# A change to a kernel

A Trainium2 kernel in raw Bass. Each change is traced through the code before it is run; then its result is given, and at the end why.

## The inputs

From the reference program:

~~~python
kernel_name = 'mk_prb_d2_jaxref_r8_d3ea71'
~~~

The reference program's inputs, by name, type and shape:

~~~text
L0_attn_x: float32 [8, 512, 128]
L0_attn_Wqkv: float32 [384, 128]
L0_attn_bqkv: float32 [384]
L0_attn_Wout: float32 [128, 128]
L0_attn_bout: float32 [128]
L0_attn_gamma: float32 [128]
L0_attn_beta: float32 [128]
L0_ffn_gate_w: float32 [8, 128]
L0_ffn_gate_up_w: float32 [8, 1024, 128]
L0_ffn_down_w: float32 [8, 128, 512]
L1_attn_Wz: float32 [2, 128, 128]
L1_attn_bz: float32 [2, 128]
L1_attn_Wh: float32 [2, 128, 128]
L1_attn_bh: float32 [2, 128]
L1_ffn_Wp: float32 [128, 128]
L1_ffn_sim_matrix: float32 [8, 128]
L1_ffn_temperature: float32 []
L1_ffn_W1: float32 [8, 128, 512]
L1_ffn_b1: float32 [8, 512]
L1_ffn_W2: float32 [8, 512, 128]
L1_ffn_b2: float32 [8, 128]
~~~

## The kernel

This version passes the check below. Parts that the changes do not touch are left out, as marked.

~~~python
import concourse.bass as bass
from concourse import mybir
from concourse.alu_op_type import AluOpType as ALU
from contextlib import ExitStack
P = 128
B, S, D = 8, 512, 128
NT = B * S // P
TPS = S // P
H, HE = 16, 8
E, F = 8, 512
FC = F // P
NBLK = 2 * NT + E
ROW = D + 2
TAG, WGT = D, D + 1
FEAT_EPS = 1e-4
LN_EPS = 1e-5
NORM_EPS = 1e-12
LOADS = 4
TPL = NT // LOADS
NXG, NXT, NYB = 8, 3, 4
NEXP = 8
BIG = 3.0e38
EARLY, SHARE = 3, 4
FEAT_POOL = 12
O_FROM = 8
ROUTE_STEPS = 60
class Chain:
    def __init__(self, engine, sem):
        self.engine, self.sem, self.n = engine, sem, 0
    def add(self, ins):
        ins.then_inc(self.sem, 1)
        self.n += 1
    def wait(self):
        self.engine.wait_ge(self.sem, self.n)
    def link(self, ins):
        self.add(ins)
        self.wait()
def after(engine, sem, n):
    if n > 0:
        engine.wait_ge(sem, n)
def build(nc, x_d, wqkv_d, bqkv_d, wout_d, bout_d, gamma_d, beta_d, gatew_d, gu_d, dw_d,
          wz_d, bz_d, wh_d, bh_d, wp_d, sim_d, temp_d, w1_d, b1_d, w2_d, b2_d, list0_d, list1_d, res_d, out_d):
    fp32, bf16 = mybir.dt.float32, mybir.dt.bfloat16
    i32, u32 = mybir.dt.int32, mybir.dt.uint32
    ACT = mybir.ActivationFunctionType
    AX = mybir.AxisListType
    ctx = ExitStack()
    with ctx:
        def sb(name, shape, dt=fp32):
            return ctx.enter_context(nc.sbuf_tensor(name, shape, dt))
        def sem(name):
            return ctx.enter_context(nc.semaphore(name))
        def sems(name, n=2):
            return [sem(f"{name}{k}") for k in range(n)]
        x = sb("x", [P, NT * D])
        xn = sb("xn", [P, NT * ROW])
        xnT = sb("xnT", [P, NT * P])
        attn_o = xnT
        gu = sb("gu", [P, E * 2 * F])
        dw = sb("dw", [P, E * FC * D])
        y = [gu[:, k * NT * D:(k + 1) * NT * D] for k in range(2)]
        big = sb("big", [P, 3 * NT * D])
        w1 = big[:, 0:E * F]
        w2 = big[:, E * F:2 * E * F]
        b1b = big[:, 2 * E * F:3 * E * F]
        b2b = sb("b2b", [P, E * D])
        scr = sb("scr", [P, 6144])
        qTb = sb("qTb", [P, 2 * S])
        tmp = sb("tmp", [P, 2048])
        ident = sb("ident", [P, P])
        ones = sb("ones", [P, NT * E])
        tri = sb("tri", [P, P])
        smask = sb("smask", [P, P + H])
        upper16 = sb("upper16", [P, P], bf16)
        ones16 = sb("ones16", [P, P], bf16)
        rev = sb("rev", [P, E])
        blk_start = sb("blk_start", [1, NBLK])
        wqkv = sb("wqkv", [P, 3 * D])
        wout = sb("wout", [P, D])
        gatew = sb("gatew", [P, E])
        wz = sb("wz", [P, 2 * D])
        wh = sb("wh", [P, 2 * D])
        wps = sb("wps", [P, D + E])
        wpT = sb("wpT", [P, D])
        bzh = sb("bzh", [P, 4])
        bzh2 = sb("bzh2", [P, 4])
        bqkvb = sb("bqkvb", [P, 3 * D])
        boutr = sb("boutr", [1, D])
        gammab = sb("gammab", [P, D])
        betab = sb("betab", [P, D])
        tempb = sb("tempb", [P, 1])
        rtemp = sb("rtemp", [P, 1])
        sim = sb("sim", [E, D])
        simn = sb("simn", [E, 4])
        simT = sb("simT", [P, E])
        state = sb("state", [P, (TPS - 1) * (P + H)])
        st = sb("st", [P, NT * 6])
        sto = sb("sto", [P, NBLK * E])
        ln = sb("ln", [P, 8 * NT])
        lg = sb("lg", [P, NT * E])
        rs = [sb(f"rs{k}", [P, NT]) for k in range(8)]
        r9 = sb("r9", [P, E + 1])
        r8 = [sb(f"r8_{k}", [P, E]) for k in range(5)]
        r8i = [sb(f"r8i_{k}", [P, E], i32) for k in range(2)]
        m16 = sb("m16", [P, NT * E], bf16)
        wgt = [sb(f"wgt{k}", [P, NT]) for k in range(2)]
        dst = [[sb(f"dst{l}_{k}", [P, NT], u32) for k in range(2)] for l in range(2)]
        bexf = sb("bexf", [1, NBLK])
        bex = [sb(f"bex{l}", [1, NBLK], i32) for l in range(2)]
        def part(a, at, size, n):
            return [a[:, at + k * size:at + (k + 1) * size] for k in range(n)]
        rt = part(tmp, 0, NT * E, 8)
        NEX = 4
        QKV_BANKS = (2, 6)
        ex = part(scr, 0, S, NEX)
        kvx = part(scr, 0, 1024, 2) + [tmp[:, 1024:2048]]
        pr = part(scr, 2048, 1024, 2)
        red = part(scr, 4096, S, 2)
        att = scr[:, 5120:5632]
        aT = scr[:, 5632:6144]
        kq = tmp[:, 0:S]
        dred, rden = part(lg, 0, TPS * H, 2)
        qT = part(qTb, 0, S, 2)
        stt = part(state, 0, P + H, TPS - 1)
        fa = part(scr, 0, F, 2)
        fh = part(scr, 1024, F, 2)
        hT = part(scr, 2048, F, 2)
        xg = part(scr, 3072, ROW, NXG)
        xgT = part(scr, 3072 + NXG * ROW, P, NXT)
        yb = part(scr, 3072 + NXG * ROW + NXT * P, D, NYB)
        sq = part(scr, 0, S, 2)
        ga, gz, gs, gh1, gh2 = (part(scr, 1024 * k, S, 2) for k in range(5))
        def col(a, k):
            return a.rearrange("p (t r) -> p t r", r=ROW)[:, :, k]
        NG = gu.shape[1] // ROW
        FILL = [(gu[:, 0:NG * ROW], 0, NG), (dw[:, 0:(NBLK - NG) * ROW], NG, NBLK - NG)]
        ps = ctx.enter_context(nc.psum_tensor("ps", [P, 8 * 512], fp32))
        bank = part(ps, 0, 512, 8)
        x_in = sems("x_in", LOADS)
        small_in, gu_in, dw_in, w2_in = sem("small_in"), sem("gu_in"), sem("dw_in"), sem("w2_in")
        list_filled = sems("list_filled")
        pool_step, dve_step = sem("pool_step"), sem("dve_step")
        consts_ready, fill_ready = sem("consts_ready"), sem("fill_ready")
        var_ready, sqrt_ready = sem("var_ready"), sem("sqrt_ready")
        rstd_ready = sem("rstd_ready")
        xn_dve, xn_act = sem("xn_dve"), sem("xn_act")
        xT_psum, xT_ready, scored = sem("xT_psum"), sem("xT_ready"), sem("scored")
        proj_psum, proj_ready, proj_read = sem("proj_psum"), sem("proj_ready"), sem("proj_read")
        gap_ready, gap_exp, picks_ready = sem("gap_ready"), sem("gap_exp"), sem("picks_ready")
        weights_ready = sem("weights_ready")
        ranks_psum, dest_ready, blocks_ready = sem("ranks_psum"), sem("dest_ready"), sem("blocks_ready")
        feat_max, feat_dve = sem("feat_max"), sem("feat_dve")
        norms_ready, sim_sq, sim_root = sem("norms_ready"), sem("sim_sq"), sem("sim_root")
        listed = sems("listed", 4)
        simn_ready, simT_psum, simT_ready = sem("simn_ready"), sem("simT_psum"), sem("simT_ready")
        qkv_psum, qkv_biased, feat_exp, feat_ready = sem("qkv_psum"), sem("qkv_biased"), sem("feat_exp"), sem("feat_ready")
        kvx_ready, kvx_pool = sem("kvx_ready"), sem("kvx_pool")
        tri_psum, ksum_psum, prod_ready = sem("tri_psum"), sem("ksum_psum"), sem("prod_ready")
        kq_ready, state_psum, state_ready = sem("kq_ready"), sem("state_psum"), sem("state_ready")
        inter_psum, sums_ready, att_ready = sem("inter_psum"), sem("sums_ready"), sem("att_ready")
        qT_psum, qT_ready, aT_psum, aT_ready = sem("qT_psum"), sem("qT_ready"), sem("aT_psum"), sem("aT_ready")
        o_psum, o_ready = sem("o_psum"), sem("o_ready")
        o_normed, attn_added = sem("o_normed"), sem("attn_added")
        xg_in = sems("xg_in", NXG)
        xgT_psum, xgT_ready = sem("xgT_psum"), sem("xgT_ready")
        gate_psum, up_psum, act_ready, pre_ready = sem("gate_psum"), sem("up_psum"), sem("act_ready"), sem("pre_ready")
        h_ready, hT_psum, hT_ready = sem("h_ready"), sem("hT_psum"), sem("hT_ready")
        y_psum, y_ready = sem("y_psum"), sem("y_ready")
        y_out = sems("y_out", NYB)
        y_in = [sems(f"y_in{l}_", LOADS) for l in range(2)]
        y_summed, x_added = sem("y_summed"), sem("x_added")
        gru_psum, gru_act, gru_scan = sem("gru_psum"), sem("gru_act"), sem("gru_scan")
        gruT_psum, gruT_added = sem("gruT_psum"), sem("gruT_added")
        out_ready, stored = sem("out_ready"), sem("stored")
        block = ctx.enter_context(nc.Block())
        SMALL = [(wqkv, wqkv_d), (wout, wout_d), (gatew, gatew_d), (wz, wz_d), (wh, wh_d), (wps[:, 0:D], wp_d),
                 (boutr, bout_d), (bzh[:, 0:2], bz_d), (bzh[:, 2:4], bh_d), (sim, sim_d)]
        BCAST = [(bqkvb, bqkv_d), (gammab, gamma_d), (betab, beta_d), (tempb, temp_d), (b2b, b2_d)]
        NSMALL = 16 * (len(SMALL) + len(BCAST))
        x_rows = x_d.rearrange("b (c p) d -> p (b c) d", p=P)
        out_rows = out_d.rearrange("b (c p) d -> p (b c) d", p=P)
        res_rows = res_d[0:2 * NT * P, :].rearrange("(t p) d -> p t d", p=P)
        lists = [list0_d, list1_d]
        def group(a, k, n=TPL):
            return a[:, k * n * D:(k + 1) * n * D].rearrange("p (t d) -> p t d", d=D)
        def heads(a, n=HE):
            return a.rearrange("p (h c) -> p h c", c=n)
        def qkv(t, k):
            return big[:, (3 * t + k) * D:(3 * t + k + 1) * D]
        def by_pool(t):
            return t >= EARLY and t % SHARE != SHARE - 1
        def outers(t):
            return sum(by_pool(i) == by_pool(t) for i in range(t + 1))
        def outer(engine, t):
            after(engine, tri_psum, t - 2)
            return engine.tensor_tensor(out=kvx[t % 3].rearrange("p (h f e) -> p h f e", h=H, f=HE),
                                        in0=heads(qkv(t, 2)).unsqueeze(3).to_broadcast([P, H, HE, HE]),
                                        in1=heads(qkv(t, 1)).unsqueeze(2).to_broadcast([P, H, HE, HE]), op=ALU.mult)
        order = [(0, 0), (0, 1)]
        for g in range(B):
            order.append((1, g))
            if g + 2 < B:
                order.append((0, g + 2))
        @block.sync
        def _(sp):
            for k in range(LOADS):
                sp.dma_start(group(x, k), x_rows[:, k * TPL:(k + 1) * TPL, :]).then_inc(x_in[k], 16)
            sp.wait_ge(small_in, NSMALL)
            sp.wait_ge(fill_ready, len(FILL))
            for l in range(2):
                for src, c0, n in FILL:
                    sp.dma_start(lists[l].rearrange("(p c) r -> p (c r)", p=P)[:, c0 * ROW:(c0 + n) * ROW], src)\
                        .then_inc(list_filled[l], 16)
            for l in range(2):
                sp.wait_ge(list_filled[l], 16 * len(FILL))
            sp.dma_start(gu[:], gu_d).then_inc(gu_in, 16)
            sp.dma_start(dw[:], dw_d).then_inc(dw_in, 16)
            def load_blocks(l):
                for k in range(2):
                    sp.wait_ge(listed[2 * l + k], 16 * NT)
                for b in range(NBLK):
                    n = l * NBLK + b
                    if b >= NXG:
                        sp.wait_ge(y_out[(n - NXG) % NYB], 16 * ((n - NXG) // NYB + 1))
# ... lines 225 to 231 left out
            def load_results(l):
                n = (l + 1) * NBLK
                for s in range(NYB):
                    sp.wait_ge(y_out[s], 16 * n // NYB)
                if l == 0:
                    sp.wait_ge(y_psum, n)
                else:
                    sp.wait_ge(x_added, LOADS)
                for k in range(LOADS):
                    for p in range(2):
                        sp.dma_start(group(y[p], k), res_rows[:, p * NT + k * TPL:p * NT + (k + 1) * TPL, :])\
                            .then_inc(y_in[l][k], 16)
# ... lines 244 to 254 left out
        def _(pool):
# ... lines 256 to 263 left out
            def select(t, pattern, base, mult, op, value):
                c.add(pool.affine_select(out=t, in_=t, compare_op=op, fill=value, base=base, pattern=pattern,
                                         channel_multiplier=mult))
# ... lines 267 to 281 left out
            def tag(l, k):
                if 2 * l + k:
                    pool.wait_ge(listed[2 * l + k - 1], 16 * NT)
                c.link(pool.iota(col(xn[:].bitcast(i32), TAG), [[P, NT]], base=k * NT * P, channel_multiplier=1))
                if k == 0:
                    pool.wait_ge(weights_ready, l + 1)
                c.link(pool.tensor_copy(col(xn[:], WGT), wgt[k][:]))
            def scatter(l, i):
                k, t = i // NT, i % NT
                if t == 0:
                    tag(l, k)
                if i == 0:
                    pool.wait_ge(dest_ready, l + 1)
                    pool.wait_ge(xn_dve, (l + 1) * NT // 2)
                    pool.wait_ge(xn_act, (l + 1) * NT // 2)
                    pool.wait_ge(list_filled[l], 16 * len(FILL))
                pool.indirect_dma_start(lists[l], bass.IndirectOffsetOnAxis(ap=dst[l][k][:, t:t + 1], axis=0),
                                        xn[:, t * ROW:(t + 1) * ROW], None).then_inc(listed[2 * l + k], 16)
            def put_result(n):
                pool.wait_ge(y_ready, n + 1)
                pool.indirect_dma_start(res_d, bass.IndirectOffsetOnAxis(ap=xg[n % NXG][:, TAG:TAG + 1].bitcast(u32), axis=0),
                                        yb[n % NYB], None).then_inc(y_out[n % NYB], 16)
            for u in range(FEAT_POOL):
                qk = big[:, 2 * u * 3 * D:(2 * u + 2) * 3 * D].rearrange("p (t c) -> p t c", t=2)[:, :, 0:2 * D]
                pool.wait_ge(feat_max, u + 1)
                c.link(pool.tensor_scalar(ex[u % NEX], ex[u % NEX], 1.0, None, ALU.min))
                pool.tensor_tensor(out=qk, in0=ex[u % NEX].rearrange("p (t c) -> p t c", t=2), in1=qk, op=ALU.add)\
                    .then_inc(feat_ready, 1)
            pool.wait_ge(feat_ready, FEAT_POOL)
            pool.wait_ge(feat_dve, NT // 2 - FEAT_POOL)
            pool.wait_ge(blocks_ready, 1)
            for t in range(NT):
# ... lines 314 to 330 left out
            def sum_results(l):
                for k in range(LOADS):
                    pool.wait_ge(y_in[l][k], 32)
                    pool.tensor_tensor(out=group(y[0], k), in0=group(y[0], k), in1=group(y[1], k), op=ALU.add)\
                        .then_inc(y_summed, 1)
# ... lines 336 to 342 left out
        def _(pe):
# ... lines 344 to 346 left out
            def cols(j, n=P):
                return slice(j * n, (j + 1) * n)
            def to_channels(l):
                for g in range(B + 1):
                    if g < B:
                        n = l * B + g
                        pe.wait_ge(xn_dve, (n + 1) * TPS // 2)
                        pe.wait_ge(xn_act, (n + 1) * TPS // 2)
                        after(pe, xT_ready, n - 1)
                        for j in range(TPS):
                            t = g * TPS + j
# ... lines 358 to 361 left out
            def to_qkv(u):
                after(pe, qkv_biased, u - 1)
                for k in range(2):
                    t = 2 * u + k
                    ins = mm(bank[QKV_BANKS[u % 2] + k][:, 0:3 * D], xnT[:, cols(t)], wqkv[:], start=True, stop=True)
                ins.then_inc(qkv_psum, 1)
            for g in to_channels(0):
                pe.wait_ge(xT_ready, g + 1)
                for j in range(TPS):
                    t = g * TPS + j
                    ins = mm(bank[4][:, cols(t, E)], xnT[:, cols(t)], gatew[:], start=True, stop=True)
                ins.then_inc(scored, 1)
                to_qkv(g)
            def ranks(l):
                pe.wait_ge(picks_ready, l + 1)
                mm(bank[5][:, 0:256], upper16[:], m16[:], start=True, stop=True)
                mm(bank[5][:, 256:512], ones16[:], m16[:], start=True, stop=True).then_inc(ranks_psum, 1)
            for u in range(B, NT // 2):
                if u == B + 4:
                    ranks(0)
                to_qkv(u)
            pe.wait_ge(simn_ready, 1)
            xpose(bank[0][:, 0:E], sim[:], ident[0:E, 0:E])
            xpose(bank[0][:, P:2 * P], wps[:, 0:D], ident[:]).then_inc(simT_psum, 1)
            pe.wait_ge(simT_ready, 1)
            mm(bank[0][:, 0:E], wpT[:], simT[:], start=True, stop=True).then_inc(simT_psum, 1)
            pe.wait_ge(simT_ready, 2)
            def running(t):
                pair = 2 * (t % 2)
                if by_pool(t):
                    pe.wait_ge(kvx_pool, outers(t))
                else:
                    pe.wait_ge(kvx_ready, outers(t))
                after(pe, prod_ready, t - 1)
                mm(bank[pair], tri[:], kvx[t % 3][:, 0:512], start=True, stop=True)
                mm(bank[pair + 1], tri[:], kvx[t % 3][:, 512:1024], start=True, stop=True).then_inc(tri_psum, 1)
            def ksums(t):
                if t % TPS == 0:
                    after(pe, kq_ready, t // TPS)
                mm(bank[6][:, cols(t % TPS)], tri[:], qkv(t, 1), start=True, stop=True).then_inc(ksum_psum, 1)
            def update(t):
                g, j = t // TPS, t % TPS
                after(pe, state_ready, g * (TPS - 1) + j)
                mm(bank[5][:, 0:P], qkv(t, 1), qkv(t, 2), start=(j == 0), stop=True, skip_group_check=True)
                mm(bank[5][:, P:P + H], qkv(t, 1), ones[:, 0:H], start=False, stop=True,
                   skip_group_check=True).then_inc(state_psum, 1)
            def across(g):
                pe.wait_ge(state_ready, (g + 1) * (TPS - 1))
                pe.wait_ge(qT_ready, g + 1)
                after(pe, sums_ready, g)
                for j in range(1, TPS):
                    lhs = qT[g % 2][:, cols(j)]
                    mm(bank[7][:, cols(j)], lhs, stt[j - 1][:, 0:P], start=True, stop=True)
                    ins = mm(bank[7][:, cols(j, H)], lhs, stt[j - 1][:, P:P + H], start=True, stop=True)
                ins.then_inc(inter_psum, 1)
            def xpose_out(g):
                pe.wait_ge(att_ready, g + 1)
                pe.wait_ge(qT_ready, g + 1)
                for j in range(TPS):
                    ins = xpose(bank[4][:, cols(j)], att[:, cols(j)], ident[:])
                ins.then_inc(aT_psum, 1)
            def project(g):
                pe.wait_ge(aT_ready, g + 1)
                for j in range(TPS):
                    mm(bank[4][:, cols(j)], ones[0:1, 0:P], boutr[:], start=True, stop=False)
                    ins = mm(bank[4][:, cols(j)], aT[:, cols(j)], wout[:], start=False, stop=True)
                ins.then_inc(o_psum, 1)
            def xpose_q(g):
                if g:
                    pe.wait_ge(o_ready, g)
                else:
                    pe.wait_ge(picks_ready, 1)
                for j in range(TPS):
                    ins = xpose(bank[4][:, cols(j)], qkv(g * TPS + j, 0), ident[:])
                ins.then_inc(qT_psum, 1)
            for g in range(B):
                t = g * TPS
                running(t)
                if g:
                    across(g - 1)
                else:
                    pe.wait_ge(dest_ready, 1)
                update(t)
                ksums(t)
                running(t + 1)
                update(t + 1)
                ksums(t + 1)
                if g:
                    xpose_out(g - 1)
                running(t + 2)
                update(t + 2)
                ksums(t + 2)
                if g:
                    project(g - 1)
                running(t + 3)
                xpose_q(g)
                ksums(t + 3)
            across(B - 1)
            def ffn(l):
                wa, wb, wid = (gu, dw[:], 2 * F) if l == 0 else (w1, w2, F)
                first = l * NBLK
                def load_xpose(n):
                    pe.wait_ge(xg_in[n % NXG], 16 * (n // NXG + 1))
                    after(pe, xgT_ready, n)
                    xpose(bank[6][:, cols(n % NXT)], xg[n % NXG][:, 0:D], ident[:]).then_inc(xgT_psum, 1)
                def expert(n):
                    return pe.value_load(bex[l][0:1, n - first:n - first + 1], min_val=0, max_val=E - 1)
                def up(n, e):
                    pe.wait_ge(xgT_ready, n + 1)
                    after(pe, pre_ready if l else act_ready, n - first - 1)
                    mm(bank[n % 2], xgT[n % NXT], wa[:, bass.ds(e * wid, F)], start=True, stop=True).then_inc(gate_psum, 1)
                    if l == 0:
                        after(pe, h_ready, n - 1)
                        mm(bank[2 + n % 2], xgT[n % NXT], wa[:, bass.ds(e * wid + F, F)], start=True, stop=True)\
                            .then_inc(up_psum, 1)
                def down(n, e):
                    pe.wait_ge(hT_ready, n + 1)
                    after(pe, y_ready, n)
                    for fc in range(FC):
                        ins = mm(bank[7][:, cols(n % 2)], hT[n % 2][:, cols(fc)],
                                 wb[:, bass.ds(e * FC * D + fc * D, D)], start=(fc == 0), stop=(fc == FC - 1))
                    ins.then_inc(y_psum, 1)
                def xpose_h(n):
                    pe.wait_ge(h_ready, n + 1)
                    after(pe, hT_ready, n)
                    for fc in range(FC):
                        ins = xpose(bank[5][:, cols(fc)], fh[n % 2][:, cols(fc)], ident[:])
                    ins.then_inc(hT_psum, 1)
                pe.wait_ge(blocks_ready, l + 1)
                load_xpose(first)
                load_xpose(first + 1)
                e = {0: expert(first)}
                for b in range(NBLK + 2):
                    n = first + b
                    if b < NBLK:
                        up(n, e[b])
                    if b + 2 < NBLK:
                        load_xpose(n + 2)
                    if l == 0 and b == 0:
                        xpose_out(B - 1)
                        pe.wait_ge(state_ready, B * (TPS - 1))
                    if l == 0 and b == 2:
                        pe.wait_ge(sums_ready, B)
                    if b >= 2:
                        down(n - 2, e.pop(b - 2))
                    if 1 <= b <= NBLK:
                        xpose_h(n - 1)
                    if l == 0 and b == 1:
                        project(B - 1)
                    if b + 1 < NBLK:
                        e[b + 1] = expert(n + 1)
            pe.wait_ge(gu_in, 16)
            pe.wait_ge(dw_in, 16)
            pe.wait_ge(kq_ready, B)
            ffn(0)
            for g in to_channels(1):
                pe.wait_ge(xT_ready, B + g + 1)
                after(pe, proj_ready, g - 1)
                for j in range(TPS):
                    at = (2 + 2 * (g % 2)) * 512 + j * 256
                    ins = mm(ps[:, at:at + D + E], xnT[:, cols(g * TPS + j)], wps[:], start=True, stop=True)
                ins.then_inc(proj_psum, 1)
            def gru(l, g):
                n = 2 * g + l if g else l
                s = l
                after(pe, gru_scan, order.index((l, g - 1)) + 1 if g else 0)
                if l:
                    pe.wait_ge(gru_scan, order.index((0, g)) + 1)
                rhs = xnT[:, cols(g, S)] if l == 0 else gh1[g % 2]
                mm(bank[2 * s], wz[:, cols(l)], rhs, start=True, stop=True)
                mm(bank[2 * s + 1], wh[:, cols(l)], rhs, start=True, stop=True).then_inc(gru_psum, 1)
            def gru_out(g):
                pe.wait_ge(gru_scan, order.index((1, g)) + 1)
                after(pe, gruT_added, g)
                for j in range(TPS):
                    ins = xpose(bank[7][:, cols(j)], gh2[g % 2][:, cols(j)], ident[:])
                ins.then_inc(gruT_psum, 1)
            gru(0, 0)
            ranks(1)
            gru(0, 1)
            for g in range(B):
                gru(1, g)
                if g + 2 < B:
                    gru(0, g + 2)
                gru_out(g)
            pe.wait_ge(w2_in, 16 * 3 * E)
            pe.wait_ge(gruT_added, B)
            pe.wait_ge(dest_ready, 2)
            ffn(1)
        @block.scalar
        def _(act):
            fn = nc.scalar.activation
            for to, src in SMALL:
                act.dma_start(to[:], src).then_inc(small_in, 16)
            for to, src in BCAST:
                act.dma_start(to[:], src.partition_broadcast(P)).then_inc(small_in, 16)
            def normalise(l, t):
                fn(xn[:, t * ROW:t * ROW + D], x[:, t * D:(t + 1) * D], ACT.Identity, bias=ln[:, 2 * NT + t:2 * NT + t + 1],
                   scale=ln[:, NT + t:NT + t + 1]).then_inc(xn_act, 1)
            def exponentials(u):
                act.wait_ge(qkv_biased, u + 1)
                after(act, feat_ready, u - NEX + 1)
                qk = big[:, 2 * u * 3 * D:(2 * u + 2) * 3 * D].rearrange("p (t c) -> p t c", t=2)[:, :, 0:2 * D]
                fn(ex[u % NEX].rearrange("p (t c) -> p t c", t=2), qk, ACT.Exp).then_inc(feat_exp, 1)
            LAG = 4
            def tokens(l):
                def root(k):
                    act.wait_ge(var_ready, (LOADS + 1) * l + k + 1)
                    c8 = slice(3 * NT + k * TPL, 3 * NT + (k + 1) * TPL)
                    d8 = slice(4 * NT + k * TPL, 4 * NT + (k + 1) * TPL)
                    fn(ln[:, d8], ln[:, c8], ACT.Sqrt).then_inc(sqrt_ready, 1)
                def normalise_group(k):
                    act.wait_ge(rstd_ready, (LOADS + 1) * l + k + 1)
                    for t in range(k * TPL + 1, (k + 1) * TPL, 2):
                        normalise(l, t)
                def evict_xT(g):
                    act.wait_ge(xT_psum, l * B + g + 1)
                    fn(xnT[:, g * S:(g + 1) * S], bank[g % 2], ACT.Copy).then_inc(xT_ready, 1)
                def evict_projection(g):
                    act.wait_ge(proj_psum, g + 1)
                    after(act, proj_read, g - 1)
                    at = (2 + 2 * (g % 2)) * 512
                    pj = ps[:, at:at + 1024].rearrange("p (j c) -> p j c", j=TPS)
                    fn(sq[g % 2].rearrange("p (j c) -> p j c", j=TPS), pj[:, :, 0:D], ACT.Square)
                    fn(lg[:, g * TPS * E:(g + 1) * TPS * E].rearrange("p (j e) -> p j e", j=TPS),
                       pj[:, :, D:D + E], ACT.Copy).then_inc(proj_ready, 1)
                def evict_sequence(g):
                    evict_xT(g)
                    if l == 0 and g >= LAG:
                        exponentials(g - LAG)
                    if l == 1 and g:
                        evict_projection(g - 1)
                root(0)
                root(1)
                if l:
                    for p in range(2):
                        act.wait_ge(listed[p], 16 * NT)
                for k in range(LOADS):
                    normalise_group(k)
                    if l == 0 and k == LOADS - 1:
                        act.wait_ge(sim_sq, 1)
                        fn(simn[:, 1:2], simn[:, 0:1], ACT.Sqrt).then_inc(sim_root, 1)
                    if k:
                        evict_sequence(2 * k - 2)
                    if k + 2 < LOADS:
                        root(k + 2)
                    if k:
                        evict_sequence(2 * k - 1)
                for g in (B - 2, B - 1):
                    evict_sequence(g)
                if l:
                    evict_projection(B - 1)
            def gap_exps(l):
                act.wait_ge(gap_ready, l + 1)
                fn(rs[5][:], rs[4][:], ACT.Exp).then_inc(gap_exp, 1)
            act.wait_ge(var_ready, 1)
            tokens(0)
            for u in range(B - LAG, NT // 2):
                exponentials(u)
                if u == B + 1:
                    gap_exps(0)
            def evict_aT(g):
                act.wait_ge(aT_psum, g + 1)
                fn(aT, bank[4], ACT.Copy).then_inc(aT_ready, 1)
            def evict_o(g):
                act.wait_ge(o_psum, g + 1)
                fn(attn_o[:, g * S:(g + 1) * S], bank[4], ACT.Copy).then_inc(o_ready, 1)
            for g in range(B):
                if g:
                    evict_aT(g - 1)
                    evict_o(g - 1)
                act.wait_ge(qT_psum, g + 1)
                fn(qT[g % 2], bank[4], ACT.Copy).then_inc(qT_ready, 1)
            def ffn(l):
                first = l * NBLK
                def evict_x(n):
                    act.wait_ge(xgT_psum, n + 1)
                    after(act, gate_psum if l else up_psum, n - NXT + 1)
                    fn(xgT[n % NXT], bank[6][:, (n % NXT) * P:(n % NXT + 1) * P], ACT.Copy).then_inc(xgT_ready, 1)
                def evict_h(n):
                    act.wait_ge(hT_psum, n + 1)
                    after(act, y_psum, n - 1)
                    fn(hT[n % 2], bank[5], ACT.Copy).then_inc(hT_ready, 1)
                evict_x(first)
                evict_x(first + 1)
                for b in range(NBLK):
                    n = first + b
                    if l == 0:
                        act.wait_ge(gate_psum, n + 1)
                        after(act, h_ready, n - 1)
                        fn(fa[n % 2], bank[n % 2], ACT.Gelu).then_inc(act_ready, 1)
                        if b == 4:
                            act.wait_ge(var_ready, LOADS + 1)
                            fn(ln[:, 4 * NT:5 * NT], ln[:, 3 * NT:4 * NT], ACT.Sqrt).then_inc(sqrt_ready, 1)
                        if O_FROM <= b < O_FROM + NT:
                            t0 = b - O_FROM
                            if t0 == 0:
                                act.wait_ge(rstd_ready, LOADS + 1)
                            fn(attn_o[:, t0 * D:(t0 + 1) * D], attn_o[:, t0 * D:(t0 + 1) * D], ACT.Identity,
                               bias=ln[:, 2 * NT + t0:2 * NT + t0 + 1], scale=ln[:, NT + t0:NT + t0 + 1]).then_inc(o_normed, 1)
                    else:
                        act.wait_ge(pre_ready, b + 1)
                        after(act, hT_psum, n - 1)
                        fn(fh[n % 2], fa[n % 2], ACT.Gelu).then_inc(h_ready, 1)
                    if b + 2 < NBLK:
                        evict_x(n + 2)
                    if l == 0 and b < 2:
                        (evict_aT, evict_o)[b](B - 1)
                    if l and b:
                        evict_h(n - 1)
                if l:
                    evict_h(first + NBLK - 1)
            ffn(0)
            tokens(1)
            act.wait_ge(norms_ready, 1)
            fn(rs[2][:], rs[0][:], ACT.Sqrt).then_inc(sqrt_ready, 1)
            gap_exps(1)
            for n, (l, g) in enumerate(order):
                act.wait_ge(gru_psum, n + 1)
                s = g % 2
                last = max([k for k in range(n) if order[k][1] % 2 == s], default=-1)
                after(act, gru_scan, last + 1)
                fn(ga[s], bank[2 * l], ACT.Sigmoid, bias=bzh2[:, l:l + 1], scale=-1.0)
                fn(gz[s], bank[2 * l], ACT.Sigmoid, bias=bzh[:, l:l + 1])
                fn(gs[s], bank[2 * l + 1], ACT.Sigmoid, bias=bzh[:, 2 + l:3 + l]).then_inc(gru_act, 1)
            ffn(1)
        @block.vector
        def _(dve):
            v = nc.vector
            c = Chain(dve, dve_step)
            def three(a, n=E):
                return a.rearrange("p (t e) -> p t e", e=n)
            def variances(stats, k0, k1):
                st6 = stats[:, k0 * 6:k1 * 6].rearrange("p (t k) -> p t k", k=6)
                mean, var, a, b2, m2 = (ln[:, k * NT + k0:k * NT + k1] for k in (0, 3, 5, 6, 7))
                c.add(v.tensor_tensor(out=a, in0=st6[:, :, 1], in1=st6[:, :, 4], op=ALU.add))
                c.add(v.tensor_tensor(out=b2, in0=st6[:, :, 1], in1=st6[:, :, 4], op=ALU.subtract))
                c.link(v.tensor_tensor(out=m2, in0=st6[:, :, 2], in1=st6[:, :, 5], op=ALU.add))
                c.add(v.tensor_scalar(mean, a, 0.5, None, ALU.mult))
                c.link(v.tensor_tensor(out=b2, in0=b2, in1=b2, op=ALU.mult))
                c.link(v.scalar_tensor_tensor(out=m2, in0=b2, scalar=D / 4.0, in1=m2, op0=ALU.mult, op1=ALU.add))
                v.tensor_scalar(var, m2, 1.0 / D, LN_EPS, ALU.mult, ALU.add).then_inc(var_ready, 1)
            def inverse_root(r, root, value, t):
                c.link(v.reciprocal(r, root))
                c.link(v.tensor_tensor(out=t, in0=r, in1=r, op=ALU.mult))
                c.link(v.tensor_tensor(out=t, in0=t, in1=value, op=ALU.mult))
                c.link(v.tensor_scalar(t, t, -0.5, 1.5, ALU.mult, ALU.add))
                c.link(v.tensor_tensor(out=r, in0=r, in1=t, op=ALU.mult))
            def rstds(k0, k1):
                mean, rstd, shift, var, root, t = (ln[:, k * NT + k0:k * NT + k1] for k in (0, 1, 2, 3, 4, 5))
                inverse_root(rstd, root, var, t)
                v.scalar_tensor_tensor(out=shift, in0=mean, scalar=-1.0, in1=rstd, op0=ALU.mult, op1=ALU.mult)\
                    .then_inc(rstd_ready, 1)
            def moments(k):
                for t in range(k * TPL, (k + 1) * TPL):
                    c.add(v.bn_stats(st[:, t * 6:(t + 1) * 6], x[:, t * D:(t + 1) * D]))
                c.wait()
                variances(st, k * TPL, (k + 1) * TPL)
            def normalise(l, k):
                dve.wait_ge(sqrt_ready, (LOADS + 1) * l + k + 1)
                rstds(k * TPL, (k + 1) * TPL)
                dve.wait_ge(rstd_ready, (LOADS + 1) * l + k + 1)
                for t in range(k * TPL, (k + 1) * TPL, 2):
                    v.tensor_scalar(xn[:, t * ROW:t * ROW + D], x[:, t * D:(t + 1) * D], ln[:, t:t + 1],
                                    ln[:, NT + t:NT + t + 1], ALU.subtract, ALU.mult).then_inc(xn_dve, 1)
            def route(l):
                eq_, cand, oh1, L2, oh2, tot, scan, dest = rt
                def per_tile(a):
                    return a[:].unsqueeze(2).to_broadcast([P, NT, E])
                revb = rev[:].unsqueeze(1).to_broadcast([P, NT, E])
                for scores, best, oh, r in ((lg[:], rs[0], oh1, rs[1]), (L2, rs[2], oh2, rs[3])):
                    yield v.tensor_reduce(out=best[:], in_=three(scores), axis=AX.X, op=ALU.max)
                    yield v.tensor_tensor(out=three(eq_), in0=three(scores), in1=per_tile(best), op=ALU.is_equal)
                    yield v.tensor_tensor(out=three(cand), in0=three(eq_), in1=revb, op=ALU.mult)
                    yield v.tensor_reduce(out=r[:], in_=three(cand), axis=AX.X, op=ALU.max)
                    yield v.tensor_tensor(out=three(oh), in0=three(cand), in1=per_tile(r), op=ALU.is_equal)
                    if oh is oh1:
                        yield v.scalar_tensor_tensor(out=L2, in0=oh1, scalar=-BIG, in1=lg[:], op0=ALU.mult, op1=ALU.add)
                v.tensor_tensor(out=m16[:].rearrange("p (e t) -> p t e", e=E), in0=three(oh1), in1=three(oh2),
                                op=ALU.add).then_inc(picks_ready, 1)
                v.tensor_tensor(out=rs[4][:], in0=rs[2][:], in1=rs[0][:], op=ALU.subtract).then_inc(gap_ready, 1)
                dve.wait_ge(ranks_psum, l + 1)
                yield v.tensor_copy(tot, bank[5][:, 256:512])
                yield v.tensor_tensor_scan(out=scan, data0=ones[:], data1=tot, initial=0.0, op0=ALU.mult, op1=ALU.add)
                ends = scan.rearrange("p (e t) -> p e t", e=E)
                yield v.tensor_copy(r9[:, 1:E + 1], ends[:, :, NT - 1])
                yield v.tensor_tensor(out=r8[0][:], in0=r9[:, 1:E + 1], in1=r9[:, 0:E], op=ALU.subtract)
                yield v.tensor_scalar(r8i[0][:], r8[0][:], float(P - 1), None, ALU.add)
                sh = P.bit_length() - 1
                yield v.tensor_scalar(r8i[1][:], r8i[0][:], sh, sh, ALU.logical_shift_right, ALU.logical_shift_left)
                yield v.tensor_copy(r8[1][:], r8i[1][:])
                yield v.tensor_tensor_scan(out=r8[2][:], data0=ones[:, 0:E], data1=r8[1][:], initial=0.0,
                                            op0=ALU.mult, op1=ALU.add)
                yield v.tensor_tensor(out=r8[3][:], in0=r8[2][:], in1=r8[1][:], op=ALU.subtract)
                yield v.tensor_tensor(out=r8[4][:], in0=r8[3][:], in1=r9[:, 0:E], op=ALU.subtract)
                dve.wait_ge(gap_exp, l + 1)
                yield v.tensor_scalar(rs[6][:], rs[5][:], 1.0, None, ALU.add)
                yield v.reciprocal(wgt[0][:], rs[6][:])
                v.tensor_tensor(out=wgt[1][:], in0=rs[5][:], in1=wgt[0][:], op=ALU.mult).then_inc(weights_ready, 1)
                yield v.tensor_tensor(out=scan, in0=scan, in1=tot, op=ALU.subtract)
                yield v.tensor_tensor(out=scan, in0=scan, in1=bank[5][:, 0:256], op=ALU.add)
                yield v.tensor_tensor(out=dest.rearrange("p (e t) -> p e t", e=E), in0=ends,
                                       in1=r8[4][:].unsqueeze(2).to_broadcast([P, E, NT]), op=ALU.add)
                for k, oh in enumerate((oh1, oh2)):
# ... lines 766 to 769 left out
                    if k:
                        ins.then_inc(dest_ready, 1)
                    else:
                        yield ins
                cmpb = sto[0:1, :]
# ... lines 775 to 778 left out
            def advance(steps, n=1):
                for _ in range(n):
                    c.wait()
                    ins = next(steps, None)
                    if ins is not None:
                        c.add(ins)
# ... lines 785 to 798 left out
            def bias(u):
                dve.wait_ge(qkv_psum, u + 1)
                pair = QKV_BANKS[u % 2]
                v.tensor_tensor(out=big[:, 2 * u * 3 * D:(2 * u + 2) * 3 * D].rearrange("p (t c) -> p t c", t=2),
                                in0=ps[:, pair * 512:(pair + 2) * 512].rearrange("p (t c) -> p t c", t=2)[:, :, 0:3 * D],
                                in1=bqkvb[:].unsqueeze(1).to_broadcast([P, 2, 3 * D]), op=ALU.add).then_inc(qkv_biased, 1)
            steps = route(0)
            bias(0)
            for u in range(NT // 2):
# ... lines 808 to 822 left out
                if u >= B:
                    advance(steps, 3)
                if u >= FEAT_POOL:
                    dve.wait_ge(feat_max, u + 1)
                    v.scalar_tensor_tensor(out=qk, in0=ex[u % NEX].rearrange("p (t c) -> p t c", t=2), scalar=1.0, in1=qk,
                                           op0=ALU.min, op1=ALU.add).then_inc(feat_dve, 1)
                if u >= B:
                    advance(steps, 2)
# ... lines 831 to 835 left out
            v.tensor_copy(wps[:, D:D + E], bank[0][:, 0:E]).then_inc(simT_ready, 1)
            dve.wait_ge(feat_ready, FEAT_POOL)
            dve.wait_ge(feat_dve, NT // 2 - FEAT_POOL)
            def query(t):
                pair = 2 * (t % 2)
                dve.wait_ge(tri_psum, t + 1)
                v.tensor_tensor(out=pr[t % 2].rearrange("p (h f e) -> p h f e", h=H, f=HE),
                                in0=ps[:, pair * 512:(pair + 2) * 512].rearrange("p (h f e) -> p h f e", h=H, f=HE),
                                in1=heads(qkv(t, 0)).unsqueeze(2).to_broadcast([P, H, HE, HE]),
                                op=ALU.mult).then_inc(prod_ready, 1)
            def reduce(t):
                g, j = t // TPS, t % TPS
                dve.wait_ge(prod_ready, t + 1)
                c.add(v.tensor_reduce(out=red[g % 2][:, j * D:(j + 1) * D], in_=heads(pr[t % 2]), axis=AX.X, op=ALU.add))
            def mask(t):
                g, j = t // TPS, t % TPS
                dve.wait_ge(state_psum, g * (TPS - 1) + j + 1)
                v.tensor_tensor(out=stt[j], in0=bank[5][:, 0:P + H], in1=smask[:], op=ALU.mult).then_inc(state_ready, 1)
            def k_sums(g):
                dve.wait_ge(ksum_psum, (g + 1) * TPS)
                qs = big[:, 3 * g * S:3 * (g + 1) * S].rearrange("p (t c) -> p t c", t=TPS)[:, :, 0:D]
                v.tensor_tensor(out=kq.rearrange("p (t c) -> p t c", t=TPS), in0=bank[6].rearrange("p (t c) -> p t c", t=TPS),
                                in1=qs, op=ALU.mult).then_inc(kq_ready, 1)
                dve.wait_ge(kq_ready, g + 1)
                c.add(v.tensor_reduce(out=dred, in_=heads(kq), axis=AX.X, op=ALU.add))
            def divide(g):
# ... lines 862 to 869 left out
                c.link(v.reciprocal(rden, rden))
                after(dve, aT_psum, g)
                v.tensor_tensor(out=heads(att), in0=heads(r), in1=rden.unsqueeze(2).to_broadcast([P, TPS * H, HE]),
                                op=ALU.mult).then_inc(att_ready, 1)
            def stats(g):
                dve.wait_ge(o_ready, g + 1)
                for t in range(g * TPS, (g + 1) * TPS):
                    c.add(v.bn_stats(sto[:, t * 6:(t + 1) * 6], attn_o[:, t * D:(t + 1) * D]))
            for t in range(3):
                outer(v, t).then_inc(kvx_ready, 1)
            for t in range(NT):
# ... lines 881 to 887 left out
                if j < TPS - 1:
                    mask(t)
                else:
                    k_sums(g)
                if j == TPS - 1 and g:
                    stats(g - 1)
            divide(B - 1)
            def ffn(l):
                first = l * NBLK
                e = {}
                def load_expert(n):
                    e[n] = dve.value_load(bex[l][0:1, n - first:n - first + 1], min_val=0, max_val=E - 1)
                def hidden(n):
                    if l == 0:
                        dve.wait_ge(up_psum, n + 1)
                        dve.wait_ge(act_ready, n + 1)
                        after(dve, hT_psum, n - 1)
                        v.tensor_tensor(out=fh[n % 2], in0=bank[2 + n % 2], in1=fa[n % 2], op=ALU.mult)\
                            .then_inc(h_ready, 1)
                    else:
                        dve.wait_ge(gate_psum, n + 1)
                        after(dve, h_ready, n - 1)
                        v.tensor_tensor(out=fa[n % 2], in0=bank[n % 2], in1=b1b[:, bass.ds(e[n] * F, F)], op=ALU.add)\
                            .then_inc(pre_ready, 1)
                def evict_h(n):
                    dve.wait_ge(hT_psum, n + 1)
                    after(dve, y_psum, n - 1)
                    v.tensor_copy(hT[n % 2], bank[5]).then_inc(hT_ready, 1)
                def evict_y(n):
                    dve.wait_ge(y_psum, n + 1)
                    if n >= NYB:
                        dve.wait_ge(y_out[n % NYB], 16 * (n // NYB))
                    src = bank[7][:, (n % 2) * P:(n % 2 + 1) * P]
                    if l:
                        c.link(v.tensor_tensor(out=yb[n % NYB], in0=src, in1=b2b[:, bass.ds(e.pop(n) * D, D)], op=ALU.add))
                        src = yb[n % NYB]
                    v.tensor_scalar(yb[n % NYB], src, xg[n % NXG][:, WGT:WGT + 1], None, ALU.mult).then_inc(y_ready, 1)
# ... lines 925 to 945 left out
            def add_results(n):
                k = n % LOADS
                dve.wait_ge(y_summed, n + 1)
                xk = x[:, k * TPL * D:(k + 1) * TPL * D]
                return v.tensor_tensor(out=xk, in0=xk, in1=y[0][:, k * TPL * D:(k + 1) * TPL * D], op=ALU.add)
            def square_sums(g):
                dve.wait_ge(proj_ready, g + 1)
                v.tensor_reduce(out=rs[7][:, g * TPS:(g + 1) * TPS], in_=heads(sq[g % 2], D), axis=AX.X, op=ALU.add)\
                    .then_inc(proj_read, 1)
# ... lines 955 to 976 left out
            def gru_add(g):
                dve.wait_ge(gruT_psum, g + 1)
                v.tensor_tensor(out=x[:, g * S:(g + 1) * S], in0=x[:, g * S:(g + 1) * S], in1=bank[7], op=ALU.add)\
                    .then_inc(gruT_added, 1)
            for n, (l, g) in enumerate(order):
# ... lines 982 to 987 left out
                if l == 1:
                    after(dve, gruT_psum, g - 1)
                else:
                    after(dve, gru_psum, order.index((1, g - 2)) + 1 if g >= 2 else 0)
                v.tensor_tensor_scan(out=h, data0=ga[s], data1=gz[s], initial=0.5, op0=ALU.mult, op1=ALU.add)\
                    .then_inc(gru_scan, 1)
# ... lines 994 to 1000 left out
def kernel(**inputs):
# ... lines 1002 to 1025 left out
    for name, v in laid.items():
        v = _np.ascontiguousarray(v)
        arrays[f"in_{name}"] = v
        args.append(nc.dram_tensor(f"in_{name}", v.shape, _mybir.dt.from_np(v.dtype), kind="ExternalInput").ap())
    f32 = _mybir.dt.float32
    for l in range(2):
        args.append(nc.dram_tensor(f"sorted_tokens{l}", (NBLK * P, ROW), f32, kind="Internal").ap())
    args.append(nc.dram_tensor("results", ((2 * NT + NBLK) * P, D), f32, kind="Internal").ap())
    args.append(nc.dram_tensor("out", (B, S, D), f32, kind="ExternalOutput").ap())
# ... lines 1035 to 1037 left out
~~~

## The check

Each version is built for the chip and then run in the instruction-level simulator with its race detector on. The run must end, and the outputs must be finite and agree with the reference within bounds. A version can fail by a data race, a semaphore race, a deadlock, NaN or inf, wrong values, a read of memory that it has not written, or a refusal by the build. The simulator fills memory that was never written with NaN and refuses most reads of bytes that still belong to an earlier tile.

## Change 1, to the kernel above

~~~diff
--- before.py
+++ after.py
@@ -20,8 +20,8 @@
 NXG, NXT, NYB = 8, 3, 4
 NEXP = 8
 BIG = 3.0e38
-EARLY, SHARE = 3, 4
-FEAT_POOL = 12
+EARLY, SHARE = 6, 4
+FEAT_POOL = 10
 O_FROM = 8
 ROUTE_STEPS = 60
 class Chain:
@@ -560,7 +560,10 @@
                    scale=ln[:, NT + t:NT + t + 1]).then_inc(xn_act, 1)
             def exponentials(u):
                 act.wait_ge(qkv_biased, u + 1)
-                after(act, feat_ready, u - NEX + 1)
+                if u - NEX < FEAT_POOL:
+                    after(act, feat_ready, u - NEX + 1)
+                else:
+                    act.wait_ge(feat_dve, u - NEX - FEAT_POOL + 1)
                 qk = big[:, 2 * u * 3 * D:(2 * u + 2) * 3 * D].rearrange("p (t c) -> p t c", t=2)[:, :, 0:2 * D]
                 fn(ex[u % NEX].rearrange("p (t c) -> p t c", t=2), qk, ACT.Exp).then_inc(feat_exp, 1)
             LAG = 4
~~~

### Trace

1. Hunk 1: `EARLY` 3→6 alters `by_pool` and `outers`, hence who writes `kvx[t % 3]` and the counts on `kvx_ready`/`kvx_pool`. `FEAT_POOL` 12→10 moves feature units u=10, 11 from GpSimd to Vector, touching `ex`, `big`, `feat_ready`, `feat_dve`. Hunk 2: `exponentials` takes its slot-reuse wait from `feat_ready` or `feat_dve`, by u.

2. Feature counts. NT//2=16. GpSimd runs `for u in range(FEAT_POOL)`, u=0..9, so `feat_ready` ends at 10. Vector runs `if u >= FEAT_POOL`, u=10..15, so `feat_dve` ends at 6. The closing waits are `FEAT_POOL`=10 and `NT // 2 - FEAT_POOL`=6, on both engines. Both totals are reached exactly.

3. Does `exponentials(u)` wait for the true last reader of `ex[u % 4]`? First trips u=0..3: n≤0, no wait. u=4: `feat_ready`≥1, unit 0. u=13: u-4=9<10, `feat_ready`≥10, unit 9. u=14: u-4=10, `feat_dve`≥1, which is unit 10, slot 2=14%4. u=15: `feat_dve`≥2, unit 11, slot 3. `feat_dve` has one incrementer, the Vector instruction that reads `ex`, so each value names one unit. Older GpSimd users of slots 2 and 3 (units 6, 7) were already waited for by `exponentials(10)` and `(11)`. The old expression would have asked `feat_ready` for 11 and 12; the new branch replaces exactly those two.

4. Are units 10 and 11 ordered on Vector? The printed code waits `feat_max >= u+1`, then reads `ex` and adds into `qk` with `scalar_tensor_tensor`, the instruction already used for u≥12. The lines issuing `feat_max` are left out; units 12..15 need the same order from them. The data differ by u only, so the operands stay legal.

5. Can the new edge Scalar←`feat_dve` close a cycle? `exponentials(14)` needs Vector's unit 10. Before that unit, iteration 10 runs `advance(steps, 3)`. Counting yields from u=8 at five per iteration, provided no unseen advance precedes: ten are gone after u=9, and the 12th `next` issues m16, the gap, and waits `ranks_psum`≥1. PE reaches `ranks(0)` after `to_qkv(11)`, which waits `qkv_biased`≥10, bias(9). That needs nothing from Scalar's exp 14. `picks_ready` is issued before the wait.

6. The `gap_exp` wait is at the 22nd `next`. Scalar gives it after `exponentials(9)`, needing `feat_ready`≥6, served by GpSimd from `feat_max`≥6. Neither relies on `feat_dve`. Vector's unit 14 needs exp 14, which needs unit 10, four iterations earlier. Only an unseen lookahead of four or more units could turn this round, and the printed structure gives no such thing.

7. Outer products. `by_pool(t)` is now t≥6 and t%4≠3. Vector: 0..5, 7, 11, ..., 31, 13 in all; GpSimd: 6, 8, 9, 10, 12, ..., 30, 19 in all; sum 32. `running(4)` waits `kvx_ready`≥5, `running(5)` 6, `running(6)` `kvx_pool`≥1, `running(7)` `kvx_ready`≥7, `running(31)` 13. The issuing loops are left out on both engines (314-330, 881-887); `for t in range(3)` still covers 0, 1, 2, all Vector's.

8. Slot reuse across the moved boundary: `outer` waits `tri_psum`≥t-2. t=4 wants 2, matmuls of tile 1 done in slot 1; t=5 wants 3, tile 2, slot 2. t=6 on GpSimd wants 4, tile 3, slot 0; `running(3)` itself waited for Vector's outer 3. Write order across engines holds.

9. Is Vector stuck on outers 4 and 5? Assuming issue three tiles ahead, outer(5) falls beside `query(2)`, which waits for the same `tri_psum`≥3. PE reaches `running(2)` after `update(1)`, needing `state_ready`≥1 from mask(0), an iteration earlier, and `prod_ready`≥1 from query(0). No cycle.

10. Inputs of Vector's outers 4, 5 are `qkv(t, 1)` and `qkv(t, 2)` of unit 2, whose features GpSimd wrote. Vector has `dve.wait_ge(feat_ready, FEAT_POOL)` before. `kvx` slots 0, 1 overlay `ex`; the first writers are still Vector's t=0, 1, after both totals. `kvx[2]` overlays the routing scratch; its first writer, t=2, did not move.

11. Weighing: every count resolves with the new constants. The riskiest new access is exp 14's write of `ex[2]` against Vector's read in unit 10, closed by `act.wait_ge(feat_dve, u - NEX - FEAT_POOL + 1)`. Remaining doubt lies in the unprinted issuing loops. The forecast is a pass.

Verdict before the run: it passes the check (chance of passing: 92 in 100).

### Result

The version passed the check.

## Why change 1 passed

A near version deadlocked:

~~~text
DeadlockException: Deadlock detected!
simulate(): machine quiescent with 11 timeline(s) still parked — deadlock:
  Core 0: ACT is stuck at I-11708 (Activation, kernel.py:565): feat_ready (Sem147) is 10 and must be >= 11. Everything found on this core that adds to it has run; PL I-471 (TensorTensor, kernel.py:308) is the last in program order.
  Core 0: PL is stuck at I-474 (EventSemaphore, just before kernel.py:285): feat_dve (Sem133) is 4 and must be >= 6. DVE I-13353 (TensorScalarPtr, kernel.py:827) would add 1, but comes 3 instructions after I-13348, where DVE is stuck; 1 more instruction would add to it.
[cut]
~~~

From that version to this one:

~~~diff
--- before.py
+++ after.py
@@ -561,5 +561,8 @@
             def exponentials(u):
                 act.wait_ge(qkv_biased, u + 1)
-                after(act, feat_ready, u - NEX + 1)
+                if u - NEX < FEAT_POOL:
+                    after(act, feat_ready, u - NEX + 1)
+                else:
+                    act.wait_ge(feat_dve, u - NEX - FEAT_POOL + 1)
                 qk = big[:, 2 * u * 3 * D:(2 * u + 2) * 3 * D].rearrange("p (t c) -> p t c", t=2)[:, :, 0:2 * D]
                 fn(ex[u % NEX].rearrange("p (t c) -> p t c", t=2), qk, ACT.Exp).then_inc(feat_exp, 1)
~~~

The easiest place to break is reuse of the four `ex` slots. With `FEAT_POOL = 10`, GpSimd adds to `feat_ready` only for units 0 to 9, so it ends at 10. Vector takes units 10 to 15 and adds to `feat_dve`, ending at 6.

The near version kept `after(act, feat_ready, u - NEX + 1)` for every u. At u=14 that asks for 11, and the message shows it: `feat_ready` "is 10 and must be >= 11", with everything that adds to it run. `feat_dve` is 4, units 10 to 13 done. Vector's unit 14 needs exp 14, so `feat_dve` cannot reach the 6 that GpSimd waits for; that Vector is parked on this exp is likely, since its own line is cut.

In this version u=14 and u=15 take `act.wait_ge(feat_dve, u - NEX - FEAT_POOL + 1)`, asking for 1 and 2. Those are units 10 and 11, the last readers of slots 2 and 3, so the wait is reachable and still protects each slot. With `FEAT_POOL = 12` the old expression never asked for more than 12, at u=15, so it was safe there. The deciding rule, that a wait must name a count its incrementers can reach and that covers the slot's last reader, comes from the code and the message.

On a chip. No chip run of this version is shown, and a pass in the simulator leaves that open.

The trace in hindsight. The forecast was right. Step 3 decided it: units 10 and 11 become the last readers for exp 14 and 15, and the old expression would ask `feat_ready` for 11 and 12, against the total of 10 in step 2. It did not spell out the deadlock, but both numbers are there and the message confirms the first. Steps 4, 5, 6, 7 and 9 leaned on left-out lines: the `feat_max` issue, the number of advances, the absence of a long lookahead, and the outer-product loops, where issue three tiles ahead was assumed. The pass settles in the simulator that no cycle or race arises from them, not the exact issue distance.

To carry over. When a constant moves work units from one engine to another, recompute the final value of each engine's semaphore and check that every slot-reuse wait covers the unit that last read that slot, with a count it can reach.
